# A change to a kernel

A Trainium2 kernel in Tile for eight cores. Each change is traced through the code before it is run; then its result is given, and at the end why.

## The reference

~~~python
import numpy as np
import jax
import jax.numpy as jnp
def _softmax(x, axis=-1):
    return jax.nn.softmax(x, axis=axis)
def _gelu(x):
    return jax.nn.gelu(x, approximate=True)
def _silu(x):
    return jax.nn.silu(x)
def _sigmoid(x):
    return jax.nn.sigmoid(x)
def _layernorm(x, axis=-1, eps=1e-05):
    m = jnp.mean(x, axis=axis, keepdims=True)
    v = jnp.var(x, axis=axis, keepdims=True)
    return (x - m) / jnp.sqrt(v + eps)
def _scatter_add(tgt, idx, src, axis=0):
    return tgt.at[idx].add(src)
def _segment_sum(src, seg, n):
    return jax.ops.segment_sum(src, seg, n)
kernel_name = 'mk_adj_ffn_d1_adj_r2_41131b'
def setup_float32(seed: int=0):
    np.random.seed(seed)
    _w = jnp.asarray
    def _rec_inputs():
        import jax
        import jax.numpy as jnp
        _gk = jax.random.key(0)
        x = -0.0005963 + 1.001 * jax.random.normal(jax.random.fold_in(_gk, 1), (1354, 256), jnp.float32)
        _w = (1.0 + jnp.arange(1354, dtype=jnp.float32)) ** (-0.5)
        _w = _w / _w.mean()
        _pij = jnp.clip(0.00295421 * _w[:, None] * _w[None, :], 0.0, 1.0)
        _a = jax.random.uniform(jax.random.fold_in(_gk, 2), (1354, 1354)) < _pij
        _af = _a.astype(jnp.float32)
        adj = _af
        return (x, adj)
    x, adj = _rec_inputs()
    def _L0_gnn_setup():
        import jax, jax.numpy as jnp
        import numpy as np
        N = 3072
        D_IN = 256
        D_OUT = 256
        DENSITY = 0.005
        key = jax.random.key(0)
        ks = jax.random.split(key, 12)
        x = jax.random.normal(ks[0], (N, D_IN), dtype=jnp.float32)
        adj_a = (jax.random.uniform(ks[1], (N, N)) < DENSITY).astype(jnp.float32)
        adj_b = (jax.random.uniform(ks[2], (N, N)) < DENSITY).astype(jnp.float32)
        W_sa = jax.random.normal(ks[3], (D_IN, D_OUT), dtype=jnp.float32) * (1.414 / np.sqrt(D_IN + D_OUT))
        a_sa = jax.random.normal(ks[4], (1, 2 * D_OUT), dtype=jnp.float32) * (1.414 / np.sqrt(1 + 2 * D_OUT))
        stdv = 1.0 / np.sqrt(D_OUT)
        W_gcnb = jax.random.uniform(ks[5], (D_IN, D_OUT), minval=-stdv, maxval=stdv, dtype=jnp.float32)
        b_gcnb = jax.random.uniform(ks[6], (D_OUT,), minval=-stdv, maxval=stdv, dtype=jnp.float32)
        s = 1.0 / np.sqrt(2 * D_IN)
        Wa = jax.random.uniform(ks[7], (1, 2 * D_IN), minval=-s, maxval=s, dtype=jnp.float32)
        ba = jax.random.uniform(ks[8], (1,), minval=-s, maxval=s, dtype=jnp.float32)
        Wb = jax.random.uniform(ks[9], (1, 2 * D_IN), minval=-s, maxval=s, dtype=jnp.float32)
        bb = jax.random.uniform(ks[10], (1,), minval=-s, maxval=s, dtype=jnp.float32)
        return {'x': x, 'adj_a': adj_a, 'adj_b': adj_b, 'W_sa': W_sa, 'a_sa': a_sa, 'W_gcnb': W_gcnb, 'b_gcnb': b_gcnb, 'Wa': Wa, 'ba': ba, 'Wb': Wb, 'bb': bb}
    _L0_gnn_all = _L0_gnn_setup()
    _L0_gnn_in = {k: v for k, v in _L0_gnn_all.items() if k in ('W_sa', 'a_sa', 'W_gcnb', 'b_gcnb', 'Wa', 'ba', 'Wb', 'bb')}
    del _L0_gnn_all
    def _L0_ffn_setup():
        import jax, jax.numpy as jnp
        import numpy as np
        E = 16
        K = 4
        NEG = jnp.float32(-1e+20)
        def _swiglu(x, w1, w2, w3):
            a = x @ w1
            return a * jax.nn.sigmoid(a) * (x @ w2) @ w3
        key = jax.random.key(0)
        ks = jax.random.split(key, 9)
        B, S, D, H = (32, 256, 256, 1365)
        s = 0.02
        return {'x': jax.random.normal(ks[0], (B, S, D), jnp.float32), 'gate_w': jax.random.normal(ks[1], (D, E), jnp.float32) * s, 'routing_bias': jnp.zeros((E,), jnp.float32), 'w1': jax.random.normal(ks[2], (E, D, H), jnp.float32) * s, 'w2': jax.random.normal(ks[3], (E, D, H), jnp.float32) * s, 'w3': jax.random.normal(ks[4], (E, H, D), jnp.float32) * s, 'sw1': jax.random.normal(ks[5], (D, H), jnp.float32) * s, 'sw2': jax.random.normal(ks[6], (D, H), jnp.float32) * s, 'sw3': jax.random.normal(ks[7], (H, D), jnp.float32) * s}
    _L0_ffn_all = _L0_ffn_setup()
    _L0_ffn_in = {k: v for k, v in _L0_ffn_all.items() if k in ('gate_w', 'routing_bias', 'w1', 'w2', 'w3', 'sw1', 'sw2', 'sw3')}
    del _L0_ffn_all
    return {'x': x, 'adj': adj, 'L0_gnn_W_sa': _L0_gnn_in['W_sa'], 'L0_gnn_a_sa': _L0_gnn_in['a_sa'], 'L0_gnn_W_gcnb': _L0_gnn_in['W_gcnb'], 'L0_gnn_b_gcnb': _L0_gnn_in['b_gcnb'], 'L0_gnn_Wa': _L0_gnn_in['Wa'], 'L0_gnn_ba': _L0_gnn_in['ba'], 'L0_gnn_Wb': _L0_gnn_in['Wb'], 'L0_gnn_bb': _L0_gnn_in['bb'], 'L0_ffn_gate_w': _L0_ffn_in['gate_w'], 'L0_ffn_routing_bias': _L0_ffn_in['routing_bias'], 'L0_ffn_w1': _L0_ffn_in['w1'], 'L0_ffn_w2': _L0_ffn_in['w2'], 'L0_ffn_w3': _L0_ffn_in['w3'], 'L0_ffn_sw1': _L0_ffn_in['sw1'], 'L0_ffn_sw2': _L0_ffn_in['sw2'], 'L0_ffn_sw3': _L0_ffn_in['sw3']}
def reference_float32(x, adj, L0_gnn_W_sa, L0_gnn_a_sa, L0_gnn_W_gcnb, L0_gnn_b_gcnb, L0_gnn_Wa, L0_gnn_ba, L0_gnn_Wb, L0_gnn_bb, L0_ffn_gate_w, L0_ffn_routing_bias, L0_ffn_w1, L0_ffn_w2, L0_ffn_w3, L0_ffn_sw1, L0_ffn_sw2, L0_ffn_sw3):
    import jax
    import jax.numpy as jnp
    def _L0_gnn_ref(x, adj_a, adj_b, W_sa, a_sa, W_gcnb, b_gcnb, Wa, ba, Wb, bb):
        import jax, jax.numpy as jnp
        import numpy as np
        N = 3072
        D_IN = 256
        D_OUT = 256
        DENSITY = 0.005
        type_sum_a = adj_a @ x
        type_sum_b = adj_b @ x
        attn_a = jax.nn.sigmoid(jnp.concatenate([type_sum_a, x], axis=1) @ Wa.T + ba)
        attn_b = jax.nn.sigmoid(jnp.concatenate([type_sum_b, x], axis=1) @ Wb.T + bb)
        h = x @ W_sa
        Hd = h.shape[1]
        s_left = h @ a_sa[0, :Hd]
        s_right = h @ a_sa[0, Hd:]
        scores = s_left[:, None] + s_right[None, :]
        e = jnp.where(adj_a != 0, jnp.exp(-jax.nn.leaky_relu(scores, 0.01)), 0.0)
        attn = e / (jnp.sum(e, axis=1, keepdims=True) + 1e-05)
        x_a = attn @ h
        x_b = adj_b @ (x @ W_gcnb) + b_gcnb
        return jax.nn.sigmoid(attn_a * x_a + attn_b * x_b)
    def _L0_ffn_ref(x, gate_w, routing_bias, w1, w2, w3, sw1, sw2, sw3):
        import jax, jax.numpy as jnp
        import numpy as np
        E = 16
        K = 4
        NEG = jnp.float32(-1e+20)
        def _swiglu(x, w1, w2, w3):
            a = x @ w1
            return a * jax.nn.sigmoid(a) * (x @ w2) @ w3
        gate_out = x @ gate_w + routing_bias
        top_v, top_i = jax.lax.top_k(gate_out, K)
        chosen = jax.nn.one_hot(top_i, E, dtype=x.dtype).sum(axis=-2)
        masked = jnp.where(chosen > 0, gate_out, NEG)
        probs = jax.nn.softmax(masked, axis=-1)
        weights = probs * chosen
        out = _swiglu(x, sw1, sw2, sw3)
        for e in range(E):
            out = out + _swiglu(x, w1[e], w2[e], w3[e]) * weights[..., e:e + 1]
        return out
    x = x + _L0_gnn_ref(_layernorm(x, axis=-1), adj, adj, L0_gnn_W_sa, L0_gnn_a_sa, L0_gnn_W_gcnb, L0_gnn_b_gcnb, L0_gnn_Wa, L0_gnn_ba, L0_gnn_Wb, L0_gnn_bb)
    x = x + _L0_ffn_ref(_layernorm(x, axis=-1)[None], L0_ffn_gate_w, L0_ffn_routing_bias, L0_ffn_w1, L0_ffn_w2, L0_ffn_w3, L0_ffn_sw1, L0_ffn_sw2, L0_ffn_sw3)[0]
    return x
_drawn_inputs = setup_float32
def setup_float32(seed=0):
    import zlib
    import numpy as np
    out = dict(_drawn_inputs(seed))
    spreads = {'L0_ffn_routing_bias': (0.0, 0.8)}
    factors = {'L0_gnn_a_sa': 2.923,
     'L0_gnn_b_gcnb': 8.0,
     'L0_gnn_Wa': 2.737,
     'L0_ffn_gate_w': 3.772,
     'L0_ffn_w1': 3.268,
     'L0_ffn_w2': 3.222,
     'L0_ffn_w3': 3.225}
    for name, (base, spread) in spreads.items():
        noise = np.random.default_rng([zlib.crc32(name.encode()), seed]).standard_normal(out[name].shape)
        drawn = base * np.exp(spread * noise) if base else spread * noise
        out[name] = jnp.asarray(drawn.astype(out[name].dtype))
    for name, factor in factors.items():
        out[name] = (out[name] * factor).astype(out[name].dtype)
    return out
def setup_inputs():
    return {k: jnp.asarray(v).astype(jnp.bfloat16) for k, v in setup_float32(0).items()}
def reference(**inputs):
    out = reference_float32(**{k: v.astype(jnp.float32) for k, v in inputs.items()})
    return jax.tree.map(lambda v: v.astype(jnp.bfloat16), out)
~~~

## The kernel

This version passes the check below.

~~~python
import concourse.bass as bass
from concourse import mybir
from concourse.masks import make_identity
BF = mybir.dt.bfloat16
F32 = mybir.dt.float32
ALU = mybir.AluOpType
ACT = mybir.ActivationFunctionType
AX = mybir.AxisListType
N, D, H, E = 1354, 256, 1365, 16
NT, LAST = 11, 74
OWN, HALF = 170, 85
HT = [128] * 10 + [85]
def input_shard_spec():
    return {}
def kernel(tc, ins, outs):
    nc = tc.nc
    out = outs[0]
    x, adj = ins["x"], ins["adj"]
    pid = nc.partition_id()
    with tc.sbuf_pool(name="const", bufs=1) as cp, \
         tc.sbuf_pool(name="work", bufs=2) as wp, \
         tc.sbuf_pool(name="wts", bufs=2) as wt, \
         tc.psum_pool(name="ps", bufs=2) as pp:
        start = pid * 169 + pid // 7
        ident = cp.tile([128, 128], BF, name="ident")
        make_identity(nc, ident[:])
        ident32 = cp.tile([128, 128], F32, name="ident32")
        make_identity(nc, ident32[:])
        xo = cp.tile([HALF, 2, D], BF, name="xo")
        nc.sync.dma_start(out=xo[:], in_=x[bass.ds(start, OWN), :].rearrange("(h p) d -> p h d", p=HALF))
        xa = cp.tile([128, NT, D], BF, name="xa")
        nc.sync.dma_start(out=xa[:, 0:10, :], in_=x[0:1280, :].rearrange("(k p) d -> p k d", p=128))
        nc.sync.dma_start(out=xa[:LAST, 10, :], in_=x[1280:N, :])
        ao = cp.tile([HALF, 2, N], BF, name="ao")
        nc.scalar.dma_start(out=ao[:], in_=adj[bass.ds(start, OWN), :].rearrange("(h p) d -> p h d", p=HALF))
        wsa = cp.tile([128, 2, D], BF, name="wsa")
        nc.scalar.dma_start(out=wsa[:], in_=ins["L0_gnn_W_sa"].rearrange("(k p) d -> p k d", p=128))
        wgc = cp.tile([128, 2, D], BF, name="wgc")
        nc.scalar.dma_start(out=wgc[:], in_=ins["L0_gnn_W_gcnb"].rearrange("(k p) d -> p k d", p=128))
        asab = cp.tile([128, 2 * D], BF, name="asab")
        nc.scalar.dma_start(out=asab[:], in_=ins["L0_gnn_a_sa"][0:1, :].to_broadcast([128, 2 * D]))
        bgc = cp.tile([HALF, D], BF, name="bgc")
        nc.scalar.dma_start(out=bgc[:], in_=ins["L0_gnn_b_gcnb"].rearrange("(o d) -> o d", o=1).to_broadcast([HALF, D]))
        wab = cp.tile([128, 4, 2], BF, name="wab")
        with nc.allow_non_contiguous_dma(reason="small"):
            nc.gpsimd.dma_start(out=wab[:, :, 0], in_=ins["L0_gnn_Wa"].rearrange("o (k p) -> p (o k)", p=128))
            nc.gpsimd.dma_start(out=wab[:, :, 1], in_=ins["L0_gnn_Wb"].rearrange("o (k p) -> p (o k)", p=128))
        bab = cp.tile([HALF, 2], BF, name="bab")
        nc.gpsimd.dma_start(out=bab[:, 0:1], in_=ins["L0_gnn_ba"].rearrange("(o d) -> o d", o=1).to_broadcast([HALF, 1]))
        nc.gpsimd.dma_start(out=bab[:, 1:2], in_=ins["L0_gnn_bb"].rearrange("(o d) -> o d", o=1).to_broadcast([HALF, 1]))
        gw = cp.tile([128, 2, E], BF, name="gw")
        nc.gpsimd.dma_start(out=gw[:], in_=ins["L0_ffn_gate_w"].rearrange("(k p) e -> p k e", p=128))
        rb = cp.tile([HALF, E], BF, name="rb")
        nc.gpsimd.dma_start(out=rb[:], in_=ins["L0_ffn_routing_bias"].rearrange("(o d) -> o d", o=1).to_broadcast([HALF, E]))
        gw32 = cp.tile([128, 2, E], F32, name="gw32")
        nc.vector.tensor_copy(out=gw32[:], in_=gw[:])
        mhalf = cp.tile([128, 1], F32, name="mhalf")
        nc.vector.memset(mhalf[:], -0.5)
        ones = cp.tile([128, 1], BF, name="ones")
        nc.vector.memset(ones[:], 1.0)
        def layernorm(src, dst, rows, tag):
            st = wp.tile([128, 6], F32, tag="bnst")
            nc.vector.bn_stats(out=st[:rows], in_=src)
            mv = wp.tile([128, 2], F32, tag="bnmv")
            nc.vector.bn_aggr(out=mv[:rows], in_=st[:rows])
            rs = wp.tile([128, 1], F32, tag="bnrs")
            nc.vector.tensor_scalar(out=rs[:rows], in0=mv[:rows, 1:2], scalar1=1e-5, scalar2=None, op0=ALU.add)
            nc.gpsimd.tensor_tensor(out=rs[:rows], in0=rs[:rows], in1=mhalf[:rows], op=ALU.pow)
            nc.vector.tensor_scalar(out=dst, in0=src, scalar1=mv[:rows, 0:1], scalar2=rs[:rows], op0=ALU.subtract, op1=ALU.mult)
        xn = cp.tile([128, NT, D], BF, name="xn")
        xno = cp.tile([HALF, 2, D], BF, name="xno")
        for h in range(2):
            layernorm(xo[:, h, :], xno[:, h, :], HALF, "o")
        for k in range(NT):
            r = 128 if k < 10 else LAST
            layernorm(xa[:r, k, :], xn[:r, k, :], r, "a")
        v = cp.tile([128, 2, 2], F32, name="v")
        junk = cp.tile([128, D], F32, name="junk")
        for k in range(2):
            for s in range(2):
                nc.vector.tensor_tensor(out=junk[:], in0=wsa[:, k, :], in1=asab[:, s * D:(s + 1) * D], op=ALU.mult)
                nc.vector.reduce_sum(out=v[:, k, s:s + 1], in_=junk[:], axis=AX.X)
        vb = cp.tile([128, 2, 2], BF, name="vb")
        nc.vector.tensor_copy(out=vb[:], in_=v[:])
        xoT = cp.tile([128, 2, OWN], BF, name="xoT")
        for k in range(2):
            for h in range(2):
                pt = pp.tile([128, HALF], BF, tag="tr")
                nc.tensor.transpose(pt[:], xno[:, h, k * 128:(k + 1) * 128], ident[:HALF, :HALF])
                nc.scalar.copy(out=xoT[:, k, h * HALF:(h + 1) * HALF], in_=pt[:])
        vlb = cp.tile([128, 2, 128], BF, name="vlb")
        for k in range(2):
            nc.vector.tensor_copy(out=vlb[:, k, :], in_=v[:, k, 0:1].to_broadcast([128, 128]))
        psl = pp.tile([128, OWN], F32, tag="a")
        for k in range(2):
            nc.tensor.matmul(psl[:], lhsT=vlb[:, k, :], rhs=xoT[:, k, :], start=(k == 0), stop=(k == 1))
        slb = cp.tile([128, OWN], F32, name="slb")
        nc.vector.tensor_copy(out=slb[:], in_=psl[:])
        psr = pp.tile([128, NT], F32, tag="b")
        for k in range(NT):
            r = 128 if k < 10 else LAST
            xt = wp.tile([128, 2, 128], BF, tag="xt")
            for d in range(2):
                pt = pp.tile([128, 128], BF, tag="tr")
                nc.tensor.transpose(pt[:, :r], xn[:r, k, d * 128:(d + 1) * 128], ident[:r, :r])
                nc.scalar.copy(out=xt[:, d, :r], in_=pt[:, :r])
            for d in range(2):
                nc.tensor.matmul(psr[:r, k:k + 1], lhsT=xt[:, d, :r], rhs=vb[:, d, 1:2], start=(d == 0), stop=(d == 1))
        sr = cp.tile([128, NT], F32, name="sr")
        nc.vector.tensor_copy(out=sr[:, 0:10], in_=psr[:, 0:10])
        nc.vector.tensor_copy(out=sr[:LAST, 10:11], in_=psr[:LAST, 10:11])
        ea = cp.tile([128, NT, 2 * OWN], BF, name="ea")
        for k in range(NT):
            r = 128 if k < 10 else LAST
            for h in range(2):
                pt = pp.tile([128, HALF], BF, tag="tr")
                nc.tensor.transpose(pt[:r, :], ao[:, h, k * 128:k * 128 + r], ident[:HALF, :HALF])
                nc.scalar.copy(out=ea[:r, k, OWN + h * HALF:OWN + (h + 1) * HALF], in_=pt[:r, :])
            s = wp.tile([128, OWN], F32, tag="s")
            nc.vector.tensor_scalar(out=s[:r], in0=slb[:r], scalar1=sr[:r, k:k + 1], scalar2=None, op0=ALU.add)
            s2 = wp.tile([128, OWN], F32, tag="s2")
            nc.vector.scalar_tensor_tensor(out=s2[:r], in0=s[:r], scalar=0.01, in1=s[:r], op0=ALU.mult, op1=ALU.max)
            ex = wp.tile([128, OWN], BF, tag="ex")
            nc.scalar.activation(out=ex[:r], in_=s2[:r], func=ACT.Exp, scale=-1.0)
            nc.vector.scalar_tensor_tensor(out=ea[:r, k, 0:OWN], in0=ea[:r, k, OWN:2 * OWN], scalar=0.0, in1=ex[:r], op0=ALU.not_equal, op1=ALU.mult)
        eaT = cp.tile([128, 2, 2 * OWN], BF, name="eaT")
        for d in range(2):
            ps = pp.tile([128, 2 * OWN], F32, tag="a")
            for k in range(NT):
                r = 128 if k < 10 else LAST
                nc.tensor.matmul(ps[:], lhsT=xn[:r, k, d * 128:(d + 1) * 128], rhs=ea[:r, k, :], start=(k == 0), stop=(k == NT - 1))
            nc.scalar.copy(out=eaT[:, d, :], in_=ps[:])
        y = cp.tile([HALF, 2, D], F32, name="y")
        xn2 = cp.tile([HALF, 2, D], F32, name="xn2")
        w = cp.tile([HALF, 2, E], F32, name="w")
        xT = cp.tile([128, 2, OWN], BF, name="xT")
        xT32 = cp.tile([128, 2, OWN], F32, name="xT32")
        for h in range(2):
            hs = slice(h * HALF, (h + 1) * HALF)
            hs2 = slice(OWN + h * HALF, OWN + (h + 1) * HALF)
            pd = pp.tile([HALF, 4], F32, tag="b")
            for k in range(NT):
                r = 128 if k < 10 else LAST
                nc.tensor.matmul(pd[:, 0:1], lhsT=ea[:r, k, hs], rhs=ones[:r], start=(k == 0), stop=(k == NT - 1))
            pg = pp.tile([HALF, 4], F32, tag="b")
            for k in range(4):
                nc.tensor.matmul(pg[:, 0:2], lhsT=(eaT[:, k, hs2] if k < 2 else xoT[:, k - 2, hs]), rhs=wab[:, k, :], start=(k == 0), stop=(k == 3))
            pa = pp.tile([HALF, D], F32, tag="a")
            for k in range(2):
                nc.tensor.matmul(pa[:], lhsT=eaT[:, k, hs], rhs=wsa[:, k, :], start=(k == 0), stop=(k == 1))
            pb = pp.tile([HALF, D], F32, tag="a")
            for k in range(2):
                nc.tensor.matmul(pb[:], lhsT=eaT[:, k, hs2], rhs=wgc[:, k, :], start=(k == 0), stop=(k == 1))
            g = wp.tile([HALF, 2], F32, tag="g")
            nc.vector.tensor_tensor(out=g[:], in0=pg[:, 0:2], in1=bab[:], op=ALU.add)
            nc.scalar.activation(out=g[:], in_=g[:], func=ACT.Tanh, scale=0.5)
            nc.vector.tensor_scalar(out=g[:], in0=g[:], scalar1=0.5, scalar2=0.5, op0=ALU.mult, op1=ALU.add)
            den = wp.tile([HALF, 1], F32, tag="den")
            nc.vector.tensor_scalar(out=den[:], in0=pd[:, 0:1], scalar1=1e-5, scalar2=None, op0=ALU.add)
            nc.vector.reciprocal(out=den[:], in_=den[:])
            nc.vector.tensor_tensor(out=den[:], in0=den[:], in1=g[:, 0:1], op=ALU.mult)
            zb = wp.tile([HALF, D], F32, tag="zb")
            nc.vector.tensor_tensor(out=zb[:], in0=pb[:], in1=bgc[:], op=ALU.add)
            nc.vector.tensor_scalar(out=zb[:], in0=zb[:], scalar1=g[:, 1:2], scalar2=None, op0=ALU.mult)
            nc.vector.scalar_tensor_tensor(out=zb[:], in0=pa[:], scalar=den[:], in1=zb[:], op0=ALU.mult, op1=ALU.add)
            nc.scalar.activation(out=zb[:], in_=zb[:], func=ACT.Tanh, scale=0.5)
            nc.vector.tensor_scalar(out=zb[:], in0=zb[:], scalar1=0.5, scalar2=0.5, op0=ALU.mult, op1=ALU.add)
            nc.vector.tensor_tensor(out=y[:, h, :], in0=zb[:], in1=xo[:, h, :], op=ALU.add)
            layernorm(y[:, h, :], xn2[:, h, :], HALF, "o")
            for k in range(2):
                pt = pp.tile([128, HALF], F32, tag="tr")
                nc.tensor.transpose(pt[:], xn2[:, h, k * 128:(k + 1) * 128], ident32[:HALF, :HALF])
                nc.scalar.copy(out=xT32[:, k, hs], in_=pt[:])
                nc.vector.tensor_copy(out=xT[:, k, hs], in_=pt[:])
            pq = pp.tile([HALF, E], F32, tag="b")
            for k in range(2):
                nc.tensor.matmul(pq[:], lhsT=xT32[:, k, hs], rhs=gw32[:, k, :], start=(k == 0), stop=(k == 1))
            lg = wp.tile([HALF, E], F32, tag="lg")
            nc.vector.tensor_tensor(out=lg[:], in0=pq[:], in1=rb[:], op=ALU.add)
            m8 = wp.tile([HALF, 8], F32, tag="m8")
            nc.vector.max(out=m8[:], in_=lg[:])
            nm = wp.tile([HALF, 1], F32, tag="nm")
            nc.vector.tensor_scalar(out=nm[:], in0=m8[:, 0:1], scalar1=-1.0, scalar2=None, op0=ALU.mult)
            ex = wp.tile([HALF, E], F32, tag="exg")
            nc.scalar.activation(out=ex[:], in_=lg[:], func=ACT.Exp, bias=nm[:])
            nc.vector.scalar_tensor_tensor(out=ex[:], in0=lg[:], scalar=m8[:, 3:4], in1=ex[:], op0=ALU.is_ge, op1=ALU.mult)
            sm = wp.tile([HALF, 1], F32, tag="sm")
            nc.vector.reduce_sum(out=sm[:], in_=ex[:], axis=AX.X)
            nc.vector.reciprocal(out=sm[:], in_=sm[:])
            nc.vector.tensor_scalar(out=w[:, h, :], in0=ex[:], scalar1=sm[:], scalar2=None, op0=ALU.mult)
        for e in range(-1, E):
            if e < 0:
                s1, s2_, s3 = ins["L0_ffn_sw1"], ins["L0_ffn_sw2"], ins["L0_ffn_sw3"]
            else:
                s1, s2_, s3 = ins["L0_ffn_w1"][e], ins["L0_ffn_w2"][e], ins["L0_ffn_w3"][e]
            w1 = wt.tile([128, 2, H], BF, tag="w1")
            nc.sync.dma_start(out=w1[:], in_=s1.rearrange("(k p) h -> p k h", p=128))
            w2 = wt.tile([128, 2, H], BF, tag="w2")
            nc.sync.dma_start(out=w2[:], in_=s2_.rearrange("(k p) h -> p k h", p=128))
            w3 = wt.tile([128, 11, D], BF, tag="w3")
            nc.sync.dma_start(out=w3[:, 0:10, :], in_=s3[0:1280, :].rearrange("(k p) d -> p k d", p=128))
            nc.sync.dma_start(out=w3[:85, 10, :], in_=s3[1280:H, :])
            hT = wp.tile([128, 11, OWN], BF, tag="hT")
            for t in range(11):
                m = HT[t]
                pa = pp.tile([128, OWN], F32, tag="a")
                for k in range(2):
                    nc.tensor.matmul(pa[:m], lhsT=w1[:, k, t * 128:t * 128 + m], rhs=xT[:, k, :], start=(k == 0), stop=(k == 1))
                pb = pp.tile([128, OWN], F32, tag="b")
                for k in range(2):
                    nc.tensor.matmul(pb[:m], lhsT=w2[:, k, t * 128:t * 128 + m], rhs=xT[:, k, :], start=(k == 0), stop=(k == 1))
                sg = wp.tile([128, OWN], F32, tag="sg")
                nc.scalar.activation(out=sg[:m], in_=pa[:m], func=ACT.Silu)
                nc.vector.tensor_tensor(out=hT[:m, t, :], in0=sg[:m], in1=pb[:m], op=ALU.mult)
            for h in range(2):
                po = pp.tile([HALF, D], F32, tag="a")
                for t in range(11):
                    m = HT[t]
                    nc.tensor.matmul(po[:], lhsT=hT[:m, t, h * HALF:(h + 1) * HALF], rhs=w3[:m, t, :], start=(t == 0), stop=(t == 10))
                nc.vector.scalar_tensor_tensor(out=y[:, h, :], in0=po[:], scalar=(1.0 if e < 0 else w[:, h, e:e + 1]), in1=y[:, h, :], op0=ALU.mult, op1=ALU.add)
        mine = cp.tile([HALF, 2, D], BF, name="mine")
        nc.vector.tensor_copy(out=mine[:], in_=y[:])
        every = cp.tile([HALF, 8, 2, D], BF, name="every")
        with tc.collective(replica_groups=[list(range(8))], shared_outs=[every[:]], sems=1) as cc:
            (recv,) = cc.sems
            cc.remote_dma_broadcast_einops(every[:], mine[:], remote_sem=recv, repeat="R p h d -> S p R h d")
            cc.wait_inc(recv, 16, acquire=[every[:]])
        for h in range(2):
            rows = HALF - h
            nc.sync.dma_start(out=out[0:1183, :].rearrange("(r q) d -> q r d", q=169)[h * HALF:h * HALF + rows], in_=every[:rows, 0:7, h, :])
        nc.scalar.dma_start(out=out[1183:1184, :], in_=every[84:85, 6, 1, :])
        nc.scalar.dma_start(out=out[1184:N, :].rearrange("(h p) d -> p h d", p=HALF), in_=every[:, 7])
~~~

## The check

Each version is built for the chip and then run in the instruction-level simulator with its race detector on. The run must end, and the outputs must be finite and agree with the reference within bounds. A version can fail by a data race, a semaphore race, a deadlock, NaN or inf, wrong values, a read of memory that it has not written, or a refusal by the build. The simulator fills memory that was never written with NaN and refuses most reads of bytes that still belong to an earlier tile. Tile gives a tile its slot at its first write; tiles of one tag take their slots in the order in which the code first writes them, while other ready work may be reordered; a deadlock over slots is found when the kernel is built.

## Change 1, to the kernel above

~~~diff
--- before.py
+++ after.py
@@ -10,6 +10,11 @@
 NT, LAST = 11, 74
 OWN, HALF = 170, 85
 HT = [128] * 10 + [85]
+S, HS, NP, BIG, DUM = 216, 108, 5, 16384.0, 1360
+TAB = DUM + S
+FL = 340
+U32, I32 = mybir.dt.uint32, mybir.dt.int32
+ET = mybir.EngineType
 def input_shard_spec():
     return {}
 def kernel(tc, ins, outs):
@@ -19,7 +24,7 @@
     pid = nc.partition_id()
     with tc.sbuf_pool(name="const", bufs=1) as cp, \
          tc.sbuf_pool(name="work", bufs=2) as wp, \
-         tc.sbuf_pool(name="wts", bufs=2) as wt, \
+         tc.sbuf_pool(name="wts", bufs=1) as wt, \
          tc.psum_pool(name="ps", bufs=2) as pp:
         start = pid * 169 + pid // 7
         ident = cp.tile([128, 128], BF, name="ident")
@@ -58,6 +63,69 @@
         nc.vector.memset(mhalf[:], -0.5)
         ones = cp.tile([128, 1], BF, name="ones")
         nc.vector.memset(ones[:], 1.0)
+        W = []
+        for j in range(NP):
+            W.append((wt.tile([128, 2, H], BF, name=f"w1_{j}"), wt.tile([128, 2, H], BF, name=f"w2_{j}"), wt.tile([128, 11, D], BF, name=f"w3_{j}")))
+        W.append(W[0])
+        def load_expert(j, e):
+            w1, w2, w3 = W[j]
+            if e is None:
+                s1, s2_, s3 = ins["L0_ffn_sw1"], ins["L0_ffn_sw2"], ins["L0_ffn_sw3"]
+            else:
+                s1, s2_, s3 = (ins["L0_ffn_w%d" % i][bass.ds(e, 1)].rearrange("o a b -> (o a) b") for i in (1, 2, 3))
+            nc.sync.dma_start(out=w1[:], in_=s1.rearrange("(k p) h -> p k h", p=128))
+            nc.sync.dma_start(out=w2[:], in_=s2_.rearrange("(k p) h -> p k h", p=128))
+            nc.sync.dma_start(out=w3[:, 0:10, :], in_=s3[0:1280, :].rearrange("(k p) d -> p k d", p=128))
+            nc.sync.dma_start(out=w3[:85, 10, :], in_=s3[1280:H, :])
+        load_expert(0, None)
+        load_expert(1, pid * 2)
+        load_expert(2, pid * 2 + 1)
+        ohs = cp.tile([128, NP, E], F32, name="ohs")
+        offs = cp.tile([128, NP], F32, name="offs")
+        gio = cp.tile([128, 8, 3], F32, name="gio")
+        nc.gpsimd.iota(gio[:], pattern=[[1, 8], [8, 3]], base=0, channel_multiplier=0, allow_small_or_imprecise_dtypes=True)
+        g3 = cp.tile([128, 3], F32, name="g3")
+        nc.vector.tensor_copy(out=g3[:], in_=gio[:, bass.ds(pid, 1), :].rearrange("p o j -> p (o j)"))
+        eio = cp.tile([128, E], F32, name="eio")
+        nc.gpsimd.iota(eio[:], pattern=[[1, E]], base=0, channel_multiplier=0, allow_small_or_imprecise_dtypes=True)
+        eoh = cp.tile([128, 2, E], F32, name="eoh")
+        nc.gpsimd.iota(eoh[:], pattern=[[-1, 2], [1, E]], base=0, channel_multiplier=0, allow_small_or_imprecise_dtypes=True)
+        c2 = cp.tile([128, 1], F32, name="c2")
+        nc.vector.tensor_scalar(out=c2[:], in0=g3[:, 0:1], scalar1=2.0, scalar2=None, op0=ALU.mult)
+        nc.vector.tensor_scalar(out=ohs[:, 0:2, :], in0=eoh[:], scalar1=c2[:], scalar2=None, op0=ALU.is_equal)
+        nc.vector.memset(offs[:, 0:2], BIG)
+        iof = cp.tile([128, S], F32, name="iof")
+        nc.gpsimd.iota(iof[:], pattern=[[1, S]], base=0, channel_multiplier=0, allow_small_or_imprecise_dtypes=True)
+        iob = cp.tile([128, S], BF, name="iob")
+        nc.vector.tensor_copy(out=iob[:], in_=iof[:])
+        one16 = cp.tile([128, E], F32, name="one16")
+        nc.vector.memset(one16[:], 1.0)
+        ndum = cp.tile([HS, 2], F32, name="ndum")
+        nc.gpsimd.iota(ndum[:], pattern=[[-HS, 2]], base=-DUM, channel_multiplier=-1, allow_small_or_imprecise_dtypes=True)
+        onesm = cp.tile([HALF, 128], BF, name="onesm")
+        nc.vector.memset(onesm[:], 1.0)
+        um = cp.tile([HALF, 128], BF, name="um")
+        nc.vector.memset(um[:], 1.0)
+        nc.gpsimd.affine_select(out=um[:], in_=um[:], pattern=[[1, 128]], compare_op=ALU.is_gt, fill=0.0, base=0, channel_multiplier=-1)
+        valid = cp.tile([HALF, 16], BF, name="valid")
+        nc.vector.memset(valid[:], 1.0)
+        vv = valid[:, 0:12].rearrange("p (r t) -> p r t", t=2)[:, :, 1]
+        nc.gpsimd.affine_select(out=vv, in_=vv, pattern=[[0, 6]], compare_op=ALU.is_gt, fill=0.0, base=HALF - 1, channel_multiplier=-1)
+        aux = cp.tile([HALF, 16, 19], BF, name="aux")
+        auf = cp.tile([HALF, 16, 2], F32, name="auf")
+        nc.gpsimd.iota(auf[:, :, 0], pattern=[[1, 16]], base=0, channel_multiplier=0, allow_small_or_imprecise_dtypes=True)
+        nc.gpsimd.iota(auf[:, :, 1], pattern=[[0, 16]], base=0, channel_multiplier=1, allow_small_or_imprecise_dtypes=True)
+        nc.vector.tensor_copy(out=aux[:, :, 16:18], in_=auf[:])
+        nc.vector.memset(aux[:, :, 18:19], 1.0)
+        M = cp.tile([HALF, 17, E], BF, name="M")
+        nc.vector.memset(M[:, 16, :], 0.0)
+        tab = nc.dram_tensor("tab", [TAB, D], BF)
+        acc = nc.dram_tensor("acc", [TAB, D], BF)
+        zero = cp.tile([HALF, 16, D], BF, name="zero")
+        nc.gpsimd.memset(zero[:], 0.0)
+        nc.scalar.dma_start(out=acc[0:DUM, :].rearrange("(s p) d -> p s d", p=HALF), in_=zero[:])
+        nc.scalar.dma_start(out=acc[DUM:TAB, :].rearrange("(p k) d -> p k d", k=3), in_=zero[:72, 0:3, :])
+        nc.scalar.dma_start(out=tab[DUM:TAB, :].rearrange("(p k) d -> p k d", k=3), in_=zero[:72, 0:3, :])
         def layernorm(src, dst, rows, tag):
             st = wp.tile([128, 6], F32, tag="bnst")
             nc.vector.bn_stats(out=st[:rows], in_=src)
@@ -188,45 +256,132 @@
             nc.vector.reduce_sum(out=sm[:], in_=ex[:], axis=AX.X)
             nc.vector.reciprocal(out=sm[:], in_=sm[:])
             nc.vector.tensor_scalar(out=w[:, h, :], in0=ex[:], scalar1=sm[:], scalar2=None, op0=ALU.mult)
-        for e in range(-1, E):
-            if e < 0:
-                s1, s2_, s3 = ins["L0_ffn_sw1"], ins["L0_ffn_sw2"], ins["L0_ffn_sw3"]
-            else:
-                s1, s2_, s3 = ins["L0_ffn_w1"][e], ins["L0_ffn_w2"][e], ins["L0_ffn_w3"][e]
-            w1 = wt.tile([128, 2, H], BF, tag="w1")
-            nc.sync.dma_start(out=w1[:], in_=s1.rearrange("(k p) h -> p k h", p=128))
-            w2 = wt.tile([128, 2, H], BF, tag="w2")
-            nc.sync.dma_start(out=w2[:], in_=s2_.rearrange("(k p) h -> p k h", p=128))
-            w3 = wt.tile([128, 11, D], BF, tag="w3")
-            nc.sync.dma_start(out=w3[:, 0:10, :], in_=s3[0:1280, :].rearrange("(k p) d -> p k d", p=128))
-            nc.sync.dma_start(out=w3[:85, 10, :], in_=s3[1280:H, :])
-            hT = wp.tile([128, 11, OWN], BF, tag="hT")
-            for t in range(11):
-                m = HT[t]
-                pa = pp.tile([128, OWN], F32, tag="a")
-                for k in range(2):
-                    nc.tensor.matmul(pa[:m], lhsT=w1[:, k, t * 128:t * 128 + m], rhs=xT[:, k, :], start=(k == 0), stop=(k == 1))
-                pb = pp.tile([128, OWN], F32, tag="b")
-                for k in range(2):
-                    nc.tensor.matmul(pb[:m], lhsT=w2[:, k, t * 128:t * 128 + m], rhs=xT[:, k, :], start=(k == 0), stop=(k == 1))
-                sg = wp.tile([128, OWN], F32, tag="sg")
-                nc.scalar.activation(out=sg[:m], in_=pa[:m], func=ACT.Silu)
-                nc.vector.tensor_tensor(out=hT[:m, t, :], in0=sg[:m], in1=pb[:m], op=ALU.mult)
-            for h in range(2):
-                po = pp.tile([HALF, D], F32, tag="a")
-                for t in range(11):
-                    m = HT[t]
-                    nc.tensor.matmul(po[:], lhsT=hT[:m, t, h * HALF:(h + 1) * HALF], rhs=w3[:m, t, :], start=(t == 0), stop=(t == 10))
-                nc.vector.scalar_tensor_tensor(out=y[:, h, :], in0=po[:], scalar=(1.0 if e < 0 else w[:, h, e:e + 1]), in1=y[:, h, :], op0=ALU.mult, op1=ALU.add)
-        mine = cp.tile([HALF, 2, D], BF, name="mine")
-        nc.vector.tensor_copy(out=mine[:], in_=y[:])
-        every = cp.tile([HALF, 8, 2, D], BF, name="every")
+        mine = cp.tile([HALF, 2, D + E], BF, name="mine")
+        nc.vector.tensor_copy(out=mine[:, :, 0:D], in_=xn2[:])
+        nc.vector.tensor_copy(out=mine[:, :, D:], in_=w[:])
+        every = cp.tile([HALF, 8, 2, D + E], BF, name="every")
         with tc.collective(replica_groups=[list(range(8))], shared_outs=[every[:]], sems=1) as cc:
             (recv,) = cc.sems
             cc.remote_dma_broadcast_einops(every[:], mine[:], remote_sem=recv, repeat="R p h d -> S p R h d")
             cc.wait_inc(recv, 16, acquire=[every[:]])
-        for h in range(2):
-            rows = HALF - h
-            nc.sync.dma_start(out=out[0:1183, :].rearrange("(r q) d -> q r d", q=169)[h * HALF:h * HALF + rows], in_=every[:rows, 0:7, h, :])
-        nc.scalar.dma_start(out=out[1183:1184, :], in_=every[84:85, 6, 1, :])
-        nc.scalar.dma_start(out=out[1184:N, :].rearrange("(h p) d -> p h d", p=HALF), in_=every[:, 7])
+        ev = every[:].rearrange("p r h d -> p (r h) d")
+        nc.scalar.dma_start(out=tab[0:DUM, :].rearrange("(s p) d -> p s d", p=HALF), in_=ev[:, :, 0:D])
+        def ffn(j, xt, n, halves, evac):
+            w1, w2, w3 = W[j]
+            hT = wp.tile([128, 11, S], BF, tag="hT")
+            for t in range(11):
+                m = HT[t]
+                pa = pp.tile([128, S], F32, tag="a")
+                for k in range(2):
+                    nc.tensor.matmul(pa[:m, :n], lhsT=w1[:, k, t * 128:t * 128 + m], rhs=xt[:, k, :], start=(k == 0), stop=(k == 1))
+                pb = pp.tile([128, S], F32, tag="b")
+                for k in range(2):
+                    nc.tensor.matmul(pb[:m, :n], lhsT=w2[:, k, t * 128:t * 128 + m], rhs=xt[:, k, :], start=(k == 0), stop=(k == 1))
+                sg = wp.tile([128, S], F32, tag="sg")
+                nc.scalar.activation(out=sg[:m, :n], in_=pa[:m, :n], func=ACT.Silu)
+                nc.vector.tensor_tensor(out=hT[:m, t, :n], in0=sg[:m, :n], in1=pb[:m, :n], op=ALU.mult)
+            r = n // halves
+            for h in range(halves):
+                po = pp.tile([128, D], F32, tag="o")
+                for t in range(11):
+                    m = HT[t]
+                    nc.tensor.matmul(po[:r], lhsT=hT[:m, t, h * r:(h + 1) * r], rhs=w3[:m, t, :], start=(t == 0), stop=(t == 10))
+                evac(h, po)
+        nc.vector.scalar_tensor_tensor(out=M[:, 0:16, :], in0=ev[:, :, D:], scalar=0.0, in1=valid[:].unsqueeze(2).to_broadcast([HALF, 16, E]), op0=ALU.is_gt, op1=ALU.mult)
+        prk = pp.tile([128, 17, E], F32, tag="o")
+        nc.tensor.matmul(prk[:].rearrange("p s e -> p (s e)"), lhsT=um[:], rhs=M[:].rearrange("p s e -> p (s e)"), start=True, stop=False)
+        for s in range(16):
+            nc.tensor.matmul(prk[:, s + 1:17, :], lhsT=onesm[:], rhs=M[:, s:s + 1, :].to_broadcast([HALF, 16 - s, E]), start=False, stop=(s == 15))
+        Z = cp.tile([HALF, 16, E], F32, name="Z")
+        nc.vector.scalar_tensor_tensor(out=Z[:], in0=prk[:HALF, 0:16, :], scalar=-BIG, in1=M[:, 0:16, :], op0=ALU.add, op1=ALU.mult)
+        nc.vector.tensor_copy(out=aux[:, :, 0:E], in_=ev[:, :, D:])
+        nb = cp.tile([128, E], F32, name="nb")
+        nc.vector.tensor_scalar(out=nb[:], in0=prk[:, 16, :], scalar1=1.0 / S, scalar2=0.5 - 0.5 / S, op0=ALU.mult, op1=ALU.add)
+        nc.vector.tensor_scalar(out=nb[:], in0=nb[:], scalar1=8388608.0, scalar2=None, op0=ALU.add)
+        nc.vector.tensor_scalar(out=nb[:], in0=nb[:], scalar1=-8388609.0, scalar2=0.0, op0=ALU.add, op1=ALU.max)
+        incl = cp.tile([128, E], F32, name="incl")
+        nc.vector.tensor_tensor_scan(out=incl[:], data0=one16[:], data1=nb[:], initial=0.0, op0=ALU.mult, op1=ALU.add)
+        excl = cp.tile([128, E], F32, name="excl")
+        nc.vector.tensor_tensor(out=excl[:], in0=incl[:], in1=nb[:], op=ALU.subtract)
+        oh = ohs[:, 2:5, :]
+        lo = cp.tile([128, 3, E], F32, name="lo")
+        g3b = g3[:].unsqueeze(2).to_broadcast([128, 3, E])
+        nc.vector.tensor_tensor(out=lo[:], in0=incl[:].unsqueeze(1).to_broadcast([128, 3, E]), in1=g3b, op=ALU.is_gt)
+        nc.vector.tensor_tensor(out=oh, in0=excl[:].unsqueeze(1).to_broadcast([128, 3, E]), in1=g3b, op=ALU.is_le)
+        nc.vector.tensor_tensor(out=oh, in0=oh, in1=lo[:], op=ALU.mult)
+        ej = cp.tile([128, 3], F32, name="ej")
+        nc.vector.tensor_tensor(out=lo[:], in0=oh, in1=eio[:].unsqueeze(1).to_broadcast([128, 3, E]), op=ALU.mult)
+        nc.vector.reduce_sum(out=ej[:], in_=lo[:], axis=AX.X)
+        eji = cp.tile([128, 3], I32, name="eji")
+        nc.vector.tensor_copy(out=eji[:], in_=ej[:])
+        for j in range(2):
+            load_expert(3 + j, nc.values_load(eji[0:1, j:j + 1], engines=[ET.SP], min_val=0, max_val=E - 1))
+        b0 = cp.tile([128, 3], F32, name="b0")
+        nc.vector.tensor_tensor(out=lo[:], in0=oh, in1=excl[:].unsqueeze(1).to_broadcast([128, 3, E]), op=ALU.mult)
+        nc.vector.reduce_sum(out=b0[:], in_=lo[:], axis=AX.X)
+        nc.vector.tensor_tensor(out=b0[:], in0=b0[:], in1=g3[:], op=ALU.subtract)
+        nc.vector.tensor_scalar(out=offs[:, 2:5], in0=b0[:], scalar1=float(S), scalar2=BIG - S, op0=ALU.mult, op1=ALU.add)
+        def prep(j):
+            zs = wp.tile([HALF, 16, E], F32, tag="zs")
+            nc.vector.tensor_tensor(out=zs[:], in0=Z[:], in1=ohs[:HALF, j:j + 1, :].to_broadcast([HALF, 16, E]), op=ALU.mult)
+            q = wp.tile([HALF, 16], F32, tag="q")
+            nc.vector.reduce_sum(out=q[:], in_=zs[:], axis=AX.X)
+            nc.vector.tensor_scalar(out=q[:], in0=q[:], scalar1=offs[:HALF, j:j + 1], scalar2=None, op0=ALU.add)
+            P = wp.tile([HALF, 16, S], BF, tag="P")
+            for s in range(16):
+                nc.vector.tensor_scalar(out=P[:, s, :], in0=iob[:HALF], scalar1=q[:, s:s + 1], scalar2=None, op0=ALU.is_equal)
+            pr = pp.tile([HS, 2, 19], F32, tag="tr")
+            for h in range(2):
+                for s in range(16):
+                    nc.tensor.matmul(pr[:, h, :], lhsT=P[:, s, h * HS:(h + 1) * HS], rhs=aux[:, s, :], start=(s == 0), stop=(s == 15))
+            rs = wp.tile([HS, 2, 19], F32, tag="rs")
+            nc.vector.tensor_copy(out=rs[:], in_=pr[:])
+            wv = wp.tile([HS, 2, E], F32, tag="wv")
+            nc.vector.tensor_tensor(out=wv[:], in0=rs[:, :, 0:E], in1=ohs[:HS, j:j + 1, :].to_broadcast([HS, 2, E]), op=ALU.mult)
+            ws = wp.tile([HS, 2], F32, tag="ws")
+            nc.vector.reduce_sum(out=ws[:], in_=wv[:], axis=AX.X)
+            rid = wp.tile([HS, 2], F32, tag="rid")
+            nc.vector.scalar_tensor_tensor(out=rid[:], in0=rs[:, :, 16], scalar=float(HALF), in1=rs[:, :, 17], op0=ALU.mult, op1=ALU.add)
+            dm = wp.tile([HS, 2], F32, tag="dm")
+            nc.vector.scalar_tensor_tensor(out=dm[:], in0=rs[:, :, 18], scalar=-1.0, in1=ndum[:], op0=ALU.add, op1=ALU.mult)
+            ri = wp.tile([HS, 2], I32, tag="ri")
+            nc.vector.tensor_tensor(out=ri[:], in0=rid[:], in1=dm[:], op=ALU.add)
+            xg = wp.tile([HS, 2, D], BF, tag="xg")
+            for h in range(2):
+                nc.gpsimd.indirect_dma_start(out=xg[:, h, :], out_offset=None, in_=tab[:, :], in_offset=bass.IndirectOffsetOnAxis(ap=ri[:, h:h + 1].bitcast(U32), axis=0))
+            return xg, ws, ri
+        def expert(j, pre):
+            xg, ws, ri = pre
+            xt = wp.tile([128, 2, S], BF, tag="xtg")
+            pt = pp.tile([128, 2, S], BF, tag="tr")
+            for h in range(2):
+                for k in range(2):
+                    nc.tensor.transpose(pt[:, k, h * HS:(h + 1) * HS], xg[:, h, k * 128:(k + 1) * 128], ident[:HS, :HS])
+            nc.scalar.copy(out=xt[:], in_=pt[:])
+            ys = wp.tile([HS, 2, D], BF, tag="ys")
+            def evac(h, po):
+                nc.vector.tensor_scalar(out=ys[:, h, :], in0=po[:HS], scalar1=ws[:, h:h + 1], scalar2=None, op0=ALU.mult)
+                nc.gpsimd.indirect_dma_start(out=acc[:, :], out_offset=bass.IndirectOffsetOnAxis(ap=ri[:, h:h + 1].bitcast(U32), axis=0), in_=ys[:, h, :], in_offset=None, compute_op=ALU.add)
+            ffn(j + 1, xt, S, 2, evac)
+        pre = prep(0)
+        yb = cp.tile([HALF, 2, D], BF, name="yb")
+        ffn(0, xT, OWN, 2, lambda h, po: nc.vector.tensor_tensor(out=yb[:, h, :], in0=po[:HALF], in1=y[:, h, :], op=ALU.add))
+        nc.scalar.dma_start(out=acc[bass.ds(pid * OWN, OWN), :].rearrange("(h p) d -> p h d", p=HALF), in_=yb[:])
+        load_expert(5, nc.values_load(eji[0:1, 2:3], engines=[ET.SP], min_val=0, max_val=E - 1))
+        for j in range(NP):
+            nxt = prep(j + 1) if j + 1 < NP else None
+            expert(j, pre)
+            pre = nxt
+        gat = cp.tile([128, 8, FL], BF, name="gat")
+        shard = cp.tile([128, FL], BF, name="shard")
+        with tc.collective(replica_groups=[list(range(8))], shared_outs=[shard[:], gat[:]], shared_ins=[acc[:, :]], sems=2) as cc:
+            s0, s1 = cc.sems
+            inc = cc.remote_dma_broadcast_einops(shard[:], acc[0:DUM, :].flatten().rearrange("(q f) -> q f", f=FL), remote_sem=s0, reduce="R (S p) f -> S p f", op=ALU.add, sizes={"S": 8})
+            cc.wait_inc(s0, inc, acquire=[shard[:]], acquire_for_writing=[acc[:, :]])
+            inc = cc.remote_dma_broadcast_einops(gat[:], shard[:], remote_sem=s1, repeat="R p f -> S p R f")
+            cc.wait_inc(s1, inc, acquire=[gat[:]])
+        of = out[:, :].flatten()
+        st = 169 * D
+        nc.sync.dma_start(out=of[0:6 * st].rearrange("(r e) -> r e", r=6)[:, 0:127 * FL].rearrange("r (p f) -> p r f", f=FL), in_=gat[0:127, 0:6, :])
+        nc.scalar.dma_start(out=of[6 * st:N * D].rearrange("(r p f) -> p r f", r=2, f=FL), in_=gat[:, 6:8, :])
+        nc.sync.dma_start(out=of[0:6 * st].rearrange("(r e) -> r e", r=6)[:, 127 * FL:].unsqueeze(0), in_=gat[127:128, 0:6, 0:st - 127 * FL])
~~~

### Trace

1. Hunks in the diff's order.
 - Constants: `S=216`, `HS=108`, `NP=5`, `DUM=1360`, `TAB=1576`, `FL=340`.
 - Pool `wts` goes to `bufs=1`.
 - Set-up: five weight sets `W`, with `W[5]` aliasing `W[0]`; index tiles; DRAM tensors `tab` and `acc`, with zero fills.
 - The dense loop over 16 experts is removed. `mine`/`every` now carry 272 columns.
 - Added: ranks in `prk` (new PSUM tag "o"), block assignment, run-time expert loads, `prep`/`expert` with gather and scatter-add, then a reduce collective, a gather collective and three output DMAs.

2. PSUM. The tags are tr, a, b and o, at two buffers each: 8 banks of 8. The largest tile is the unchanged `ps`, 340*4 = 1360 B; `prk` is 17*16*4 = 1088 B; the new `pt` is 2*216*2 = 864 B. All are under 2048 B.

3. SBUF. One weight set is 5460+5460+5632 = 16552 B, so five take 82760 B. Constant tiles come to about 70 KB (`every` 8704, `zero` 8192, `ea` 7480, `xa` and `xn` 5632 each, `gat` 5440, `ao` 5416, the rest small). Work tiles at two buffers come to about 40 KB (`P` 13824, `hT` 9504, the others 2 KB or less a pair). The total is near 193 KB. The Trainium skill gives about 208 KiB usable, so more than 15 KB stays free.

4. Duplicated rows. `start` is 169*pid for 0..6 and 1184 for 7. Core 0 owns rows 0..169 and core 1 owns 169..338, so row (h=1, p=84) of cores 0..5 is a duplicate; core 6 ends at 1183 and overlaps nothing. `valid[:, 0:12]` with t=1 names those six slots, and `84 - p > 0` clears only p=84. Each token is dispatched once.

5. Ranks. `um[q,p]` keeps `p - q > 0`, an exclusive prefix. The first matmul, `start=True`, covers all 17 slots. At s=0 the next adds slot 0's count to slots 1..16, at s=7 to 8..16, at s=15 to 16 alone. Only one matmul clears bits, so nothing is lost. Slot 16 of `M` is zeroed, hence `prk[:, 16, :]` holds the totals on all 128 partitions. `Z` and `nb` each take one PSUM input.

6. Block counts. For n=216, 1+0.5-0.0023 rounds to 1, giving 0 extras; n=217 gives 1.5023, which rounds to 2, giving 1; n=0 gives -1, lifted to 0 by the max. Can 24 extra blocks be too few? Assignments total 5416; the sum of floor((n-1)/216) is at most 25, reached only when almost every n is just above a multiple of 216. With 16 irregular counts it lies nearer 17. This closes on likelihood, not on a bound.

7. Assignment. `gio[c,j] = c + 8j`, so core 3 has g = 3, 11, 19. `excl <= g < incl` selects one expert or none. `eoh == 2*pid` gives e = 2pid and 2pid+1, matching `load_expert(1, pid*2)` and `load_expert(2, pid*2+1)`. `eji` is an exact integer in 0..15, written before `values_load`; with no expert it is 0.

8. Positions. In a fixed pass q = rank-16384+16384 = rank. In a pooled pass, q = rank-216-216b. An unselected slot gives 16384 or 16384-216(1+b); with no block the least is 16384-24*216 = 11200. None lands in 0..215. `iob` holds integers below 256, exact in bf16. `P` therefore has at most one 1 per column.

9. Row ids. `pr` gives weights, s, p and a count. A filled column yields 85s+p. An empty one yields `(0-1)*ndum = 1360+108h+p`, at most 1360+215 = 1575 < 1576. So all ids in one scatter are distinct, as the Trainium skill's DMA page requires for accumulating scatters. The two groups h=0 and h=1 of `pr` share a bank, and h=1's `start` clears the bits; the skill's PSUM page says bits only, not data, and h=0 is already complete.

10. Unwritten reads. `tab` rows 0..1359 come from `ev`, 1360..1575 from `zero[:72, 0:3, :]` (72*3 = 216). `acc` is zeroed over both ranges. `aux` columns 0:16, 16:18 and 18:19 are all written. `ohs` gets 0:2 early and 2:5 through `oh`, `offs` likewise. `xg` is fully gathered: 108 rows per half. Everything read has a writer ahead of it.

11. Feed-forward. `prep(0)` precedes `ffn(0, xT, 170, 2)`, with r=85 for `po[:HALF]`. `expert(j)` runs `W[1]`..`W[5]` with n=216, r=108. `load_expert(5, …)` overwrites `W[0]` and is written after `ffn(0)`; it is the same tile object, so the overwrite waits for those matmuls. In the transposes, segments of 108 bf16 start at 0, 216, 432 and 648 B: even length and 4-byte aligned, so the packed word writes land correctly.

12. Slots. `xg`, `ws` and `ri` have two buffers. `prep(1)` is written before `expert(0)`, and `prep(2)` after `expert(0)`'s last reader of set 0. In `ffn` each `pa` and `pb` is consumed before its slot is needed two trips later. `prk`'s readers come before `po`'s third use. No cycle appears.

13. DRAM order. Could the `yb` store, the zero fill and ten scatter-adds on `acc` overlap? The skill says an accumulate loses concurrent writes and that queue order does not help, so semaphores are needed. Each scatter names `acc[:, :]` whole and each gather names `tab[:, :]`, so every pair overlaps visibly. `acc` and `tab` are `nc.dram_tensor`, not pool tiles; whether accesses to them are ordered is not printed. `shared_ins=[acc[:, :]]` and `acquire_for_writing` show that accesses to that tensor are at least known to the collective. This stays the main doubt.

14. Collectives. 1360*256 = 348160 = 8*128*340, and each core's slice, 170*256 = 43520 = 128*340, aligns with its rows. Waits use the returned `inc`. The first exchange keeps 16 with the same pattern and a wider last dimension. `shard` has no prior write: if `reduce` added into its old contents, the result would be NaN. The pattern `R (S p) f -> S p f` describes a full reduction over R; its internals are not printed. `gat` is a shared output acquired through `s1`.

15. Output. 169*256 = 43264 = 127*340+84; the blocks of six cores are written as 127 full runs and then 84 elements. The tail is 346624-259584 = 87040 = 2*43520. Every output element is written once, and the dropped row 84 is the duplicate.

16. Operands and precision. GpSimd touches only SBUF or DRAM. Every `reduce_sum` writes F32. Scatter and reduce add bf16 values: a token gets a base, four weighted experts and a cross-core sum, an error of a few bf16 roundings, probably within bounds.

17. Weighing. No certain fault was found. The riskiest access is the repeated scatter-add into `acc`, closed as far as printed by `out=acc[:, :]` on each one, which makes the overlaps explicit. Next come the bf16 accumulation and the reduce into `shard`. The forecast is a pass, with a race on `acc` as the main alternative.

Verdict before the run: it passes the check (chance of passing: 73 in 100).

### Result

The version passed the check.

## Why change 1 passed

A near version gave wrong values:

~~~text
AssertionError: relative error 1.060571e+00 > 2e-2
assert 1.0605706447356924 < 0.02
~~~

From that version to this one:

~~~diff
--- before.py
+++ after.py
@@ -99,4 +99,6 @@
         iob = cp.tile([128, S], BF, name="iob")
         nc.vector.tensor_copy(out=iob[:], in_=iof[:])
+        one16 = cp.tile([128, E], F32, name="one16")
+        nc.vector.memset(one16[:], 1.0)
         ndum = cp.tile([HS, 2], F32, name="ndum")
         nc.gpsimd.iota(ndum[:], pattern=[[-HS, 2]], base=-DUM, channel_multiplier=-1, allow_small_or_imprecise_dtypes=True)
@@ -299,5 +301,5 @@
         nc.vector.tensor_scalar(out=nb[:], in0=nb[:], scalar1=-8388609.0, scalar2=0.0, op0=ALU.add, op1=ALU.max)
         incl = cp.tile([128, E], F32, name="incl")
-        nc.vector.tensor_tensor_scan(out=incl[:], data0=nb[:], data1=nb[:], initial=0.0, op0=ALU.add, op1=ALU.bypass)
+        nc.vector.tensor_tensor_scan(out=incl[:], data0=one16[:], data1=nb[:], initial=0.0, op0=ALU.mult, op1=ALU.add)
         excl = cp.tile([128, E], F32, name="excl")
         nc.vector.tensor_tensor(out=excl[:], in0=incl[:], in1=nb[:], op=ALU.subtract)
@@ -313,5 +315,5 @@
         eji = cp.tile([128, 3], I32, name="eji")
         nc.vector.tensor_copy(out=eji[:], in_=ej[:])
-        for j in range(3):
+        for j in range(2):
             load_expert(3 + j, nc.values_load(eji[0:1, j:j + 1], engines=[ET.SP], min_val=0, max_val=E - 1))
         b0 = cp.tile([128, 3], F32, name="b0")
@@ -366,4 +368,5 @@
         ffn(0, xT, OWN, 2, lambda h, po: nc.vector.tensor_tensor(out=yb[:, h, :], in0=po[:HALF], in1=y[:, h, :], op=ALU.add))
         nc.scalar.dma_start(out=acc[bass.ds(pid * OWN, OWN), :].rearrange("(h p) d -> p h d", p=HALF), in_=yb[:])
+        load_expert(5, nc.values_load(eji[0:1, 2:3], engines=[ET.SP], min_val=0, max_val=E - 1))
         for j in range(NP):
             nxt = prep(j + 1) if j + 1 < NP else None
~~~

The change could most easily have broken at `W.append(W[0])`: the fifth routed pass, which is the third pooled block, reuses the shared expert's weight tiles. What keeps it right is that `load_expert(5, …)` is written after `ffn(0, xT, OWN, 2, …)`. Tile orders reads and writes of one tile in the order the code writes them, so the load waits for the shared expert's matmuls.

The near version used `for j in range(3)`, which put that load before `ffn(0, …)`. Every core's shared expert would then use a routed expert's weights, unweighted and for every token. That is fully ordered, so the detector has nothing to report and only the values are wrong. The routed weights carry factors of about 3.2 each and the shared ones none, so a relative error near 1.06 is plausible.

The scan differs as well: `op0=ALU.add, op1=ALU.bypass` became a product with `one16` plus `nb`, which is plainly a running sum. What `bypass` returns is not printed. If it returned `data1`, `incl` would equal `nb` and `excl` would be 0, so the extra blocks would be misassigned. The message does not separate the two edits, and neither alone was run. The ordering fault follows from the code; the scan fault is at most likely.

On a chip. No chip run of this version is shown, and a pass in the simulator leaves that open.

The trace in hindsight. Step 11 decided it: the reload of `W[0]` "is written after `ffn(0)`". Step 7 relied on `excl <= g < incl` without checking that the scan forms a running sum, the other line that changed.

Step 12's "`prk`'s readers come before `po`'s third use" is true but names too late a use. With two buffers of tag "o", `prk` and the first `po` take both slots, so the second `po` reclaims `prk`'s; its readers `Z` and `nb` are still written earlier. Step 4's "core 6 ends at 1183 and overlaps nothing" holds only for core 6's last row: its first, 1014, is core 5's duplicate, which `valid` does clear.

Step 6 rested on likelihood: (5416-16)/216 = 25 against 24 blocks; the pass shows only that no loss large enough to break the bounds occurred on these inputs. Steps 13 and 14 left open the ordering on `acc` and the reduce into `shard`. The run settles both in the simulator, and the pull reads all 8 cores' `acc` as sources.

To carry over. When a change lets a second load reuse a weight tile, check that the load is written after the last reader of the old contents. Tile keeps the written order of one tile's reads and writes faithfully, so a load hoisted too early gives wrong values and no race.
